# A change to a kernel

A Trainium2 kernel in Tile for eight cores. Each change is traced through the code before it is run; then its result is given, and at the end why.

## The inputs

From the reference program:

~~~python
kernel_name = 'mk_decoder_postln_d1_seqx_r8_08af9e'
~~~

The reference program's inputs, by name, type and shape, before any split over the cores:

~~~text
x: bfloat16 [2, 256, 512]
ctx_4096: bfloat16 [2, 512, 512]
L0_attn_A_log: bfloat16 [512, 16]
L0_attn_D: bfloat16 [512]
L0_attn_x_proj_w: bfloat16 [48, 512]
L0_attn_dt_proj_w: bfloat16 [512, 16]
L0_attn_dt_proj_b: bfloat16 [512]
L0_xattn_Wq: bfloat16 [512, 4096]
L0_xattn_Wk: bfloat16 [512, 1024]
L0_xattn_Wv: bfloat16 [512, 1024]
L0_xattn_Wo: bfloat16 [4096, 512]
L0_xattn_q_norm_w: bfloat16 [128]
L0_xattn_k_norm_w: bfloat16 [128]
L0_ffn_W_gate: bfloat16 [512, 8]
L0_ffn_b_gate: bfloat16 [8]
L0_ffn_W_e: bfloat16 [8, 512, 512]
L0_ffn_b_e: bfloat16 [8, 512]
~~~

## The kernel

This version passes the check below. Lines that stand in the diff are not repeated here, as marked.

~~~python
from concourse import mybir
import concourse.bass as bass
BF = mybir.dt.bfloat16
FH = mybir.dt.float16
F32 = mybir.dt.float32
U32 = mybir.dt.uint32
I32 = mybir.dt.int32
ET = mybir.EngineType
ACT = mybir.ActivationFunctionType
ALU = mybir.AluOpType
RG = [list(range(8))]
def input_shard_spec():
    quad = ("core_b", "hbm")
    return {
        "x": ("core_a", None, None),
        "ctx_4096": ("core_a", None, None),
        "L0_attn_A_log": (quad, None),
        "L0_attn_D": (quad,),
        "L0_attn_dt_proj_w": (quad, None),
        "L0_attn_dt_proj_b": (quad,),
        "L0_xattn_Wq": (None, quad),
        "L0_xattn_Wk": (None, quad),
# ... lines 23 to 89 stand in the diff
        P.memset(mean1b[:], 1.0 / 512)
# ... lines 91 to 99 stand in the diff
        P.affine_select(out=drow[:], in_=drow[:], pattern=[[-32, 4], [0, 128]], compare_op=ALU.is_equal,
                        fill=0.0, base=0, channel_multiplier=1)
        sel = sb([128, 2, 2, 2, 16], FH, "sel")
        P.memset(sel[:], 0.0)
        idv = identh[:].rearrange("p (b r t) -> p b r t", b=2, r=4)
        selv = sb([128, 2, 16], FH, "selv")
        P.tensor_add(selv[:], idv[:, :, 0], idv[:, :, 1])
        P.tensor_add(selv[:], selv[:], idv[:, :, 2])
        for hh in range(2):
# ... lines 109 to 357 stand in the diff
                        dn = wrk.tile([128, 1], F32, name="dn")
                        S.activation(pq[:], f_ps[:, 0:768], ACT.Exp, bias=nm[:], accum_out=dn[:])
# ... lines 360 to 417 stand in the diff
        V.max(top[:], lg[:])
        msk = sb([128, 8], F32, "msk")
        V.tensor_scalar(msk[:], lg[:], top[:, 1:2], 0.5, ALU.is_ge, ALU.mult)
        mj = sb([128, 4], F32, "mj")
# ... lines 422 to 441 stand in the diff
        o = sb([64, 512], BF, "o")
        layer_norm(r_ps, o, "b")
        gat = sb([128, 4, 512], BF, "gat")
        with tc.collective(replica_groups=RG, shared_outs=[gat[:]], sems=1) as cc:
            (recv,) = cc.sems
            cc.remote_dma_broadcast_einops(gat[:], o[:], remote_sem=recv, repeat="R (h t) f -> S (R t) h f",
                                           sizes={"h": 4})
            cc.wait_inc(recv, 16, acquire=[gat[:]])
        SY.dma_start(out=outs[0].rearrange("b (h p) d -> p (b h) d", p=128), in_=gat[:])
~~~

## The check

Each version is built for the chip and then run in the instruction-level simulator with its race detector on. The run must end, and the outputs must be finite and agree with the reference within bounds. A version can fail by a data race, a semaphore race, a deadlock, NaN or inf, wrong values, a read of memory that it has not written, or a refusal by the build. The simulator fills memory that was never written with NaN and refuses most reads of bytes that still belong to an earlier tile. Tile gives a tile its slot at its first write; tiles of one tag take their slots in the order in which the code first writes them, while other ready work may be reordered; a deadlock over slots is found when the kernel is built. The race detector takes semaphore waits and drains, with what follows from them, as order. Queue order serves between TensorE's matmuls and transposes, except in the row-tile case below; on another engine it does not order a compute instruction's write after an earlier compute instruction's read, whatever the distance. It also counts as data races, when nothing orders them, two engines on one PSUM bank and 32-partition quadrant, reads included; two matmuls from different row tiles of one tiling mode into one bank and quadrant; and two Pool instructions in which different Q7 cores both read or both write the same 16 partitions, the cores being counted from each operand's start partition. A wait on an engine's compute instruction covers its earlier compute instructions. Most reads of SBUF or PSUM bytes last written under another tensor's name are refused, padding included.

## Change 1, to the kernel above

~~~diff
--- before.py
+++ after.py
@@ -23,67 +23,179 @@
         "L0_xattn_Wv": (None, quad),
         "L0_xattn_Wo": (quad, None),
     }
+BANK = 2048
+LIMIT = 3600.0
 def kernel(tc, ins, outs):
     nc = tc.nc
     V, S, P, T, SY = nc.vector, nc.scalar, nc.gpsimd, nc.tensor, nc.sync
     with tc.sbuf_pool(name="cst", bufs=1) as cst, tc.sbuf_pool(name="wrk", bufs=2) as wrk, \
-            tc.psum_pool(name="psa", bufs=2) as psa, tc.psum_pool(name="psb", bufs=4) as psb:
-        def A2(name, dt=F32):
-            return psa.tile([128, 1024], dt, name=name, tag="a")
-        def B1(name, shape=(128, 512), dt=F32):
-            return psb.tile(list(shape), dt, name=name, tag="b")
+            tc.psum_pool(name="ps", bufs=1) as ps:
+        def bank(name, first, n=1, shape=(128, 512), dt=F32):
+            return ps.tile(list(shape), dt, name=name, tag="bank%d_%d" % (first, n), bufs=n, offset=first * BANK)
+        def misc(name, shape=(128, 512), dt=F32):
+            return bank(name, 6, 2, shape, dt)
         def sb(shape, dt, name):
             return cst.tile(list(shape), dt, name=name)
+        def after(dma, ins_):
+            tc.add_manual_dep(dma.ins, ins_.ins.name,
+                              mybir.DependencyInfo(mybir.DependencyClass.Sync, mybir.DependencyReason.DATA),
+                              reason="load order")
         S.preload_act_table_set("natural_log_exp_and_others")
         pid = V.partition_id()
         x_sb = sb([128, 2, 512], BF, "x_sb")
-        SY.dma_start(out=x_sb[:], in_=ins["x"][0].rearrange("(t p) d -> p t d", p=128))
+        for t in range(2):
+            SY.dma_start(out=x_sb[:, t], in_=ins["x"][0, t * 128:(t + 1) * 128, :])
+        dtw = sb([128, 16], BF, "dtw")
+        SY.dma_start(out=dtw[:], in_=ins["L0_attn_dt_proj_w"][:, :])
         xpw = sb([48, 512], BF, "xpw")
-        S.dma_start(out=xpw[:], in_=ins["L0_attn_x_proj_w"][:, :])
-        dtw = sb([128, 17], BF, "dtw")
-        S.dma_start(out=dtw[:, 0:16], in_=ins["L0_attn_dt_proj_w"][:, :])
-        S.dma_start(out=dtw[:, 16:17], in_=ins["L0_attn_dt_proj_b"][:].unsqueeze(1))
+        SY.dma_start(out=xpw[:], in_=ins["L0_attn_x_proj_w"][:, :])
         alog = sb([128, 16], BF, "alog")
-        S.dma_start(out=alog[:], in_=ins["L0_attn_A_log"][:, :])
+        SY.dma_start(out=alog[:], in_=ins["L0_attn_A_log"][:, :])
+        dtb = sb([1, 128], BF, "dtb")
+        SY.dma_start(out=dtb[:], in_=ins["L0_attn_dt_proj_b"][:].unsqueeze(0))
         dvec = sb([128, 1], BF, "dvec")
-        S.dma_start(out=dvec[:], in_=ins["L0_attn_D"][:].unsqueeze(1))
+        SY.dma_start(out=dvec[:], in_=ins["L0_attn_D"][:].unsqueeze(1))
+        qnw = sb([128, 1], BF, "qnw")
+        SY.dma_start(out=qnw[:], in_=ins["L0_xattn_q_norm_w"][:].unsqueeze(1))
+        knw = sb([128, 1], BF, "knw")
+        SY.dma_start(out=knw[:], in_=ins["L0_xattn_k_norm_w"][:].unsqueeze(1))
         ctx = sb([128, 4, 512], BF, "ctx")
         SY.dma_start(out=ctx[:], in_=ins["ctx_4096"][0].rearrange("(t p) d -> p t d", p=128))
         wk = sb([128, 4, 256], BF, "wk")
         SY.dma_start(out=wk[:], in_=ins["L0_xattn_Wk"].rearrange("(k p) c -> p k c", p=128))
         wv = sb([128, 4, 256], BF, "wv")
         SY.dma_start(out=wv[:], in_=ins["L0_xattn_Wv"].rearrange("(k p) c -> p k c", p=128))
-        qnw = sb([128, 1], BF, "qnw")
-        SY.dma_start(out=qnw[:], in_=ins["L0_xattn_q_norm_w"][:].unsqueeze(1))
-        knw = sb([128, 1], BF, "knw")
-        SY.dma_start(out=knw[:], in_=ins["L0_xattn_k_norm_w"][:].unsqueeze(1))
         wq = sb([128, 4, 1024], BF, "wq")
         SY.dma_start(out=wq[:], in_=ins["L0_xattn_Wq"].rearrange("(k p) c -> p k c", p=128))
         wo = sb([128, 8, 512], BF, "wo")
-        SY.dma_start(out=wo[:], in_=ins["L0_xattn_Wo"].rearrange("(h p) c -> p h c", p=128))
         wg = sb([128, 4, 8], BF, "wg")
-        SY.dma_start(out=wg[:], in_=ins["L0_ffn_W_gate"].rearrange("(k p) e -> p k e", p=128))
         bg = sb([1, 8], BF, "bg")
-        SY.dma_start(out=bg[:], in_=ins["L0_ffn_b_gate"][:].unsqueeze(0))
         be = sb([1, 8, 512], BF, "be")
-        SY.dma_start(out=be[:], in_=ins["L0_ffn_b_e"][:, :].unsqueeze(0))
         we = sb([128, 8, 4, 512], BF, "we")
         ident = sb([128, 128], BF, "ident")
         P.memset(ident[:], 1.0)
         P.affine_select(out=ident[:], in_=ident[:], pattern=[[-1, 128]], compare_op=ALU.is_equal,
                         fill=0.0, base=0, channel_multiplier=1)
+        onesb = sb([128, 256], BF, "onesb")
+        V.memset(onesb[:], 1.0)
         identh = sb([128, 128], FH, "identh")
-        P.tensor_copy(identh[:], ident[:])
-        identq = sb([128, 128], FH, "identq")
-        P.tensor_scalar_mul(identq[:], ident[:], 0.25)
+        V.tensor_copy(identh[:], ident[:])
+        eps5 = sb([128, 1], F32, "eps5")
+        V.memset(eps5[:], 1e-5)
+        eps6 = sb([128, 1], F32, "eps6")
+        V.memset(eps6[:], 1e-6)
         fold = sb([128, 256], FH, "fold")
         P.memset(fold[:], 1.0)
         P.affine_select(out=fold[:], in_=fold[:], pattern=[[-16, 256]], compare_op=ALU.is_ge,
                         fill=0.0, base=2048, channel_multiplier=1)
         P.affine_select(out=fold[:], in_=fold[:], pattern=[[16, 256]], compare_op=ALU.is_ge,
                         fill=0.0, base=15 - 2048, channel_multiplier=-1)
-        onesb = sb([128, 128], BF, "onesb")
-        P.memset(onesb[:], 1.0)
+        xT_ps = bank("xT_ps", 0, 1, (128, 4, 256), BF)
+        xT = sb([128, 4, 256], BF, "xT")
+        for t in range(2):
+            for k in range(4):
+                T.transpose(xT_ps[:, k, t * 128:(t + 1) * 128], x_sb[:, t, k * 128:(k + 1) * 128], ident[:])
+        V.tensor_copy(xT[:, 0:2], xT_ps[:, 0:2])
+        S.copy(xT[:, 2:4], xT_ps[:, 2:4])
+        dtwT_ps = bank("dtwT_ps", 2, 1, (16, 128), BF)
+        T.transpose(dtwT_ps[:], dtw[:], ident[:])
+        dtwT = sb([16, 128], BF, "dtwT")
+        S.copy(dtwT[:], dtwT_ps[:])
+        w2_ps = bank("w2_ps", 3, 1, (128, 4, 128))
+        for k in range(4):
+            T.matmul(w2_ps[:, k, :], lhsT=xpw[0:16, k * 128:(k + 1) * 128], rhs=dtwT[:], start=True, stop=True)
+        w2 = sb([128, 4, 128], FH, "w2")
+        S.copy(w2[:], w2_ps[:])
+        wp_ps = bank("wp_ps", 1, 1, (128, 4, 48), BF)
+        for k in range(4):
+            T.transpose(wp_ps[:, k, :], xpw[:, k * 128:(k + 1) * 128], ident[0:48, 0:48])
+        z_ps = bank("z_ps", 5, 1, (128, 256))
+        T.matmul(z_ps[:], lhsT=dtb[:], rhs=onesb[0:1, :], start=True, stop=False)
+        for k in range(4):
+            T.matmul(z_ps[:], lhsT=w2[:, k, :], rhs=xT[:, k, :], start=False, stop=k == 3)
+        za = sb([128, 256], F32, "za")
+        S.activation(za[:], z_ps[:], ACT.Abs)
+        S.activation(za[:], za[:], ACT.Exp, scale=-1.0)
+        S.activation(za[:], za[:], ACT.Ln, bias=1.0)
+        dt = sb([128, 256], FH, "dt")
+        V.scalar_tensor_tensor(dt[:], z_ps[:], 0.0, za[:], ALU.max, ALU.add)
+        xo = sb([128, 256], BF, "xo")
+        V.tensor_copy(xo[:], xT[:, bass.ds(pid % 4, 1), :].rearrange("p a f -> p (a f)"))
+        u = sb([128, 256], FH, "u")
+        V.tensor_tensor(u[:], dt[:], xo[:], ALU.mult)
+        wB = sb([128, 4, 8, 16], BF, "wB")
+        V.tensor_copy(wB[:], wp_ps[:, :, 16:32].unsqueeze(2).to_broadcast([128, 4, 8, 16]))
+        wC = sb([128, 4, 8, 16], BF, "wC")
+        V.tensor_copy(wC[:], wp_ps[:, :, 32:48].unsqueeze(2).to_broadcast([128, 4, 8, 16]))
+        amat = sb([128, 16], F32, "amat")
+        S.activation(amat[:], alog[:], ACT.Exp)
+        amh = sb([128, 16], FH, "amh")
+        V.tensor_scalar_mul(amh[:], amat[:], -1.0)
+        ea = sb([128, 128, 16], FH, "ea")
+        for c in range(4):
+            V.tensor_tensor(ea[:, c * 32:(c + 1) * 32, :],
+                            identh[:, c * 32:(c + 1) * 32].unsqueeze(2).to_broadcast([128, 32, 16]),
+                            amh[:].unsqueeze(1).to_broadcast([128, 32, 16]), ALU.mult)
+        bc_ps = bank("bc_ps", 4, 1, (128, 2, 256))
+        for i, w in enumerate((wB, wC)):
+            for k in range(4):
+                T.matmul(bc_ps[:, i, :], lhsT=w[:, k].rearrange("p a b -> p (a b)"), rhs=xT[:, k, :],
+                         start=k == 0, stop=k == 3)
+        bcs = sb([128, 2, 256], FH, "bcs")
+        S.copy(bcs[:], bc_ps[:])
+        d1 = sb([128, 1], F32, "d1")
+        V.tensor_scalar_add(d1[:], dvec[:], 1.0)
+        sg, gates = [], []
+        prev = None
+        for hf in range(2):
+            tsl = slice(hf * 128, hf * 128 + 128)
+            y_ps = bank("y_ps", 4, 1, (128, 128))
+            cur = []
+            for c in range(2):
+                da_ps = ps.tile([128, 1024], F32, name="da_ps", tag="da", bufs=1, offset=0)
+                ub_ps = ps.tile([128, 1024], F32, name="ub_ps", tag="ub", bufs=1, offset=2 * BANK)
+                for q in range(8):
+                    g = c * 8 + q
+                    T.matmul(da_ps[:, q * 128:(q + 1) * 128],
+                             lhsT=ea[:, g * 8:(g + 1) * 8, :].rearrange("p a b -> p (a b)"), rhs=dt[:, tsl],
+                             start=True, stop=True)
+                for q in range(8):
+                    g = c * 8 + q
+                    T.matmul(ub_ps[:, q * 128:(q + 1) * 128],
+                             lhsT=identh[:, g * 8:(g + 1) * 8].unsqueeze(2).to_broadcast([128, 8, 16]), rhs=u[:, tsl],
+                             start=True, stop=True)
+                da = sb([128, 8, 130], F32, "da%d%d" % (hf, c))
+                P.memset(da[:, :, 0:2], 0.0)
+                S.activation(da[:, :, 2:130], da_ps[:].rearrange("p (a b) -> p a b", a=8), ACT.Exp)
+                ub = sb([128, 8, 130], FH, "ub%d%d" % (hf, c))
+                if prev is None:
+                    P.memset(ub[:, :, 0:2], 0.0)
+                else:
+                    P.memset(ub[:, :, 0:1], 0.0)
+                    P.tensor_copy(ub[:, :, 1:2], prev[c][:, :, 129:130])
+                us = wrk.tile([128, 8, 128], FH, name="us")
+                S.copy(us[:].rearrange("p a b -> p (a b)"), ub_ps[:])
+                eng = V if (hf == 0 and c == 0) else P
+                eng.tensor_tensor(ub[:, :, 2:130], us[:], bcs[:, 0:1, tsl].to_broadcast([128, 8, 128]), ALU.mult)
+                h = sb([128, 8, 130], FH, "h%d%d" % (hf, c))
+                V.tensor_tensor_scan(h[:].rearrange("p a b -> p (a b)"), da[:].rearrange("p a b -> p (a b)"),
+                                     ub[:].rearrange("p a b -> p (a b)"), 0.0, ALU.mult, ALU.add)
+                hc = wrk.tile([128, 8, 128], FH, name="hc")
+                V.tensor_tensor(hc[:], h[:, :, 2:130], bcs[:, 1:2, tsl].to_broadcast([128, 8, 128]), ALU.mult)
+                for q in range(8):
+                    g = c * 8 + q
+                    T.matmul(y_ps[:], lhsT=fold[:, 128 - g * 8:256 - g * 8], rhs=hc[:, q, :],
+                             start=g == 0, stop=g == 15)
+                cur.append(h)
+            prev = cur
+            s_own = sb([128, 128], FH, "s_own%d" % hf)
+            V.scalar_tensor_tensor(s_own[:], xo[:, tsl], d1[:], y_ps[:], ALU.mult, ALU.add)
+            g1 = sb([128, 8, 128], FH, "sg%d" % hf)
+            with tc.collective(replica_groups=RG, shared_outs=[g1[:]], sems=1) as cc:
+                (recv,) = cc.sems
+                cc.remote_dma_broadcast_einops(g1[:], s_own[:], remote_sem=recv, repeat="R p f -> S p R f")
+                cc.wait_inc(recv, 16, acquire=[g1[:]])
+            sg.append(g1)
         mean1 = sb([128, 128], FH, "mean1")
         P.memset(mean1[:], 1.0 / 512)
         mean1b = sb([128, 128], BF, "mean1b")
@@ -91,9 +203,9 @@
         qcol = sb([128, 15], BF, "qcol")
         P.memset(qcol[:], 0.0)
         P.memset(qcol[:, 7:8], 1.0 / 128)
-        qrow = sb([8, 8, 128], FH, "qrow")
+        qrow = sb([4, 4, 128], FH, "qrow")
         P.memset(qrow[:], 1.0)
-        P.affine_select(out=qrow[:], in_=qrow[:], pattern=[[-1, 8], [0, 128]], compare_op=ALU.is_equal,
+        P.affine_select(out=qrow[:], in_=qrow[:], pattern=[[-1, 4], [0, 128]], compare_op=ALU.is_equal,
                         fill=0.0, base=0, channel_multiplier=1)
         drow = sb([128, 4, 128], BF, "drow")
         P.memset(drow[:], 1.0)
@@ -109,249 +221,195 @@
             P.tensor_add(sel[:, hh, :, hh, :], selv[:], idv[:, :, 3])
         stk = sb([128, 64], FH, "stk")
         P.tensor_add(stk[:], identh[:, 0:64], identh[:, 64:128])
-        eps5 = sb([128, 1], F32, "eps5")
-        P.memset(eps5[:], 1e-5)
-        eps6 = sb([128, 1], F32, "eps6")
-        P.memset(eps6[:], 1e-6)
-        xT_ps = B1("xT_ps", (128, 4, 256), BF)
-        for t in range(2):
-            for k in range(4):
-                T.transpose(xT_ps[:, k, t * 128:(t + 1) * 128], x_sb[:, t, k * 128:(k + 1) * 128], ident[:])
-        xT = sb([128, 4, 256], BF, "xT")
-        V.tensor_copy(xT[:], xT_ps[:])
-        xo = sb([128, 256], BF, "xo")
-        V.tensor_copy(xo[:], xT[:, bass.ds(pid % 4, 1), :].rearrange("p a f -> p (a f)"))
-        wp_ps = B1("wp_ps", (128, 4, 48), BF)
-        for k in range(4):
-            T.transpose(wp_ps[:, k, :], xpw[:, k * 128:(k + 1) * 128], ident[0:48, 0:48])
-        wdt = sb([128, 4, 16], BF, "wdt")
-        S.copy(wdt[:], wp_ps[:, :, 0:16])
-        wB = sb([128, 4, 8, 16], BF, "wB")
-        V.tensor_copy(wB[:], wp_ps[:, :, 16:32].unsqueeze(2).to_broadcast([128, 4, 8, 16]))
-        wC = sb([128, 4, 8, 16], BF, "wC")
-        V.tensor_copy(wC[:], wp_ps[:, :, 32:48].unsqueeze(2).to_broadcast([128, 4, 8, 16]))
-        dtwT_ps = B1("dtwT_ps", (17, 128), BF)
-        T.transpose(dtwT_ps[:], dtw[:], ident[:])
-        dtwT = sb([17, 128], BF, "dtwT")
-        S.copy(dtwT[:], dtwT_ps[:])
-        din_ps = B1("din_ps", (16, 256))
-        for k in range(4):
-            T.matmul(din_ps[:], lhsT=wdt[:, k, :], rhs=xT[:, k, :], start=k == 0, stop=k == 3)
-        din = sb([17, 256], FH, "din")
-        P.memset(din[:], 1.0)
-        V.tensor_copy(din[0:16, :], din_ps[:])
-        z_ps = B1("z_ps", (128, 256))
-        T.matmul(z_ps[:], lhsT=dtwT[:], rhs=din[:], start=True, stop=True)
-        amat = sb([128, 16], F32, "amat")
-        S.activation(amat[:], alog[:], ACT.Exp)
-        ea = sb([128, 128, 16], FH, "ea")
-        V.scalar_tensor_tensor(ea[:], ident[:].unsqueeze(2).to_broadcast([128, 128, 16]), -1.0,
-                               amat[:].unsqueeze(1).to_broadcast([128, 128, 16]), ALU.mult, ALU.mult)
-        e1 = sb([128, 128, 16], FH, "e1")
-        V.tensor_copy(e1[:], ident[:].unsqueeze(2).to_broadcast([128, 128, 16]))
-        bc_ps = B1("bc_ps", (128, 2, 256))
-        for i, w in enumerate((wB, wC)):
-            for k in range(4):
-                T.matmul(bc_ps[:, i, :], lhsT=w[:, k].rearrange("p a b -> p (a b)"), rhs=xT[:, k, :],
-                         start=k == 0, stop=k == 3)
-        bcs = sb([128, 2, 256], FH, "bcs")
-        S.copy(bcs[:], bc_ps[:])
-        za = sb([128, 256], F32, "za")
-        S.activation(za[:], z_ps[:], ACT.Abs)
-        S.activation(za[:], za[:], ACT.Exp, scale=-1.0)
-        S.activation(za[:], za[:], ACT.Ln, bias=1.0)
-        dt = sb([128, 256], FH, "dt")
-        V.scalar_tensor_tensor(dt[:], z_ps[:], 0.0, za[:], ALU.max, ALU.add)
-        u = sb([128, 256], FH, "u")
-        V.tensor_tensor(u[:], dt[:], xo[:], ALU.mult)
-        y_ps = B1("y_ps", (128, 256))
-        for c in range(4):
-            da_ps = A2("da_ps")
-            ub_ps = A2("ub_ps")
-            for q in range(4):
-                g = c * 4 + q
-                sl = slice(q * 256, (q + 1) * 256)
-                T.matmul(da_ps[:, sl], lhsT=ea[:, g * 8:(g + 1) * 8, :].rearrange("p a b -> p (a b)"), rhs=dt[:],
-                         start=True, stop=True)
-                T.matmul(ub_ps[:, sl], lhsT=e1[:, g * 8:(g + 1) * 8, :].rearrange("p a b -> p (a b)"), rhs=u[:],
-                         start=True, stop=True)
-            da = wrk.tile([128, 4, 256], F32, name="da")
-            S.activation(da[:].rearrange("p a b -> p (a b)"), da_ps[:], ACT.Exp)
-            P.memset(da[:, :, 0:1], 0.0)
-            ub = wrk.tile([128, 4, 256], FH, name="ub")
-            S.copy(ub[:].rearrange("p a b -> p (a b)"), ub_ps[:])
-            V.tensor_tensor(ub[:], ub[:], bcs[:, 0:1, :].to_broadcast([128, 4, 256]), ALU.mult)
-            h = wrk.tile([128, 4, 256], FH, name="h")
-            V.tensor_tensor_scan(h[:].rearrange("p a b -> p (a b)"), da[:].rearrange("p a b -> p (a b)"),
-                                 ub[:].rearrange("p a b -> p (a b)"), 0.0, ALU.mult, ALU.add)
-            hc = wrk.tile([128, 4, 256], FH, name="hc")
-            V.tensor_tensor(hc[:], h[:], bcs[:, 1:2, :].to_broadcast([128, 4, 256]), ALU.mult)
-            for q in range(4):
-                g = c * 4 + q
-                T.matmul(y_ps[:], lhsT=fold[:, 128 - g * 8:256 - g * 8], rhs=hc[:, q, :],
-                         start=g == 0, stop=g == 15)
-        d1 = sb([128, 1], F32, "d1")
-        V.tensor_scalar_add(d1[:], dvec[:], 1.0)
-        s_own = sb([128, 256], FH, "s_own")
-        V.scalar_tensor_tensor(s_own[:], xo[:], d1[:], y_ps[:], ALU.mult, ALU.add)
-        sg = sb([128, 8, 256], FH, "sg")
-        with tc.collective(replica_groups=RG, shared_outs=[sg[:]], sems=1) as cc:
-            (recv,) = cc.sems
-            cc.remote_dma_broadcast_einops(sg[:], s_own[:], remote_sem=recv, repeat="R p f -> S p R f")
-            cc.wait_inc(recv, 16, acquire=[sg[:]])
+        wqk = sb([128, 1], F32, "wqk")
+        P.tensor_tensor(wqk[:], qnw[:], knw[:], ALU.mult)
+        wsq = sb([128, 1], F32, "wsq")
+        P.tensor_tensor(wsq[:], wqk[:], wqk[:], ALU.mult)
+        P.tensor_scalar_mul(wqk[:], wqk[:], 128 ** -0.5)
+        identf = sb([128, 128], F32, "identf")
+        P.tensor_copy(identf[:], ident[:])
+        wb = sb([128, 128], F32, "wb")
+        P.tensor_copy(wb[:], wsq[:].to_broadcast([128, 128]))
+        wm_ps = misc("wm_ps", (128, 128))
+        T.matmul(wm_ps[:], lhsT=wb[:], rhs=identf[:], start=True, stop=True)
+        wm = sb([128, 1], F32, "wm")
+        V.reduce_max(wm[:], wm_ps[:], axis=mybir.AxisListType.X)
+        gate = sb([128, 1], F32, "gate")
+        V.tensor_scalar(gate[:], wm[:], LIMIT / 128, None, ALU.is_le)
+        unsafe = sb([1, 1], I32, "unsafe")
+        V.tensor_scalar(unsafe[:], wm[0:1, :], LIMIT / 128, None, ALU.is_gt)
+        uns = nc.values_load(unsafe[:], engines=(ET.PE, ET.Activation, ET.DVE), min_val=0, max_val=1)
         cT = sb([128, 4, 512], BF, "cT")
         for k in range(4):
-            cT_ps = B1("cT_ps", (128, 512), BF)
+            cT_ps = misc("cT_ps", (128, 512), BF)
             for t in range(4):
                 T.transpose(cT_ps[:, t * 128:(t + 1) * 128], ctx[:, t, k * 128:(k + 1) * 128], ident[:])
-            V.tensor_copy(cT[:, k, :], cT_ps[:])
-        wqk = sb([128, 1], F32, "wqk")
-        V.tensor_scalar(wqk[:], qnw[:], knw[:], 128 ** -0.5, ALU.mult, ALU.mult)
+            S.copy(cT[:, k, :], cT_ps[:])
         kT = sb([128, 2, 768], FH, "kT")
         ksq = sb([128, 2, 768], BF, "ksq")
         vv = sb([128, 6, 256], BF, "vv")
-        def keys_values(src, nt, off):
-            n = nt * 128
-            for j in range(2):
-                k_ps = B1("k_ps")
-                for k in range(4):
-                    T.matmul(k_ps[:, 0:n], lhsT=wk[:, k, j * 128:(j + 1) * 128], rhs=src[:, k, :],
-                             start=k == 0, stop=k == 3)
-                S.activation(ksq[:, j, off:off + n], k_ps[:, 0:n], ACT.Square)
+        rk = sb([128, 2, 6], F32, "rk")
+        def keys(src, j, off, n, on_v):
+            k_ps = misc("k_ps")
+            for k in range(4):
+                T.matmul(k_ps[:, 0:n], lhsT=wk[:, k, j * 128:(j + 1) * 128], rhs=src[:, k, :],
+                         start=k == 0, stop=k == 3)
+            S.activation(ksq[:, j, off:off + n], k_ps[:, 0:n], ACT.Square)
+            if on_v:
                 V.tensor_scalar_mul(kT[:, j, off:off + n], k_ps[:, 0:n], wqk[:])
-            for t in range(nt):
-                v_ps = B1("v_ps", (128, 256))
-                for k in range(4):
-                    T.matmul(v_ps[:], lhsT=src[:, k, t * 128:(t + 1) * 128], rhs=wv[:, k, :],
-                             start=k == 0, stop=k == 3)
-                V.tensor_copy(vv[:, off // 128 + t, :], v_ps[:])
-        def key_norms(i0, i1, name):
+            else:
+                S.mul(kT[:, j, off:off + n], k_ps[:, 0:n], wqk[:])
+        def key_norms(i0, i1):
             n = i1 - i0
-            ks = psb.tile([128, 2, n], F32, name="ks_" + name, tag="b")
+            ks = misc("ks_ps", (128, 2, n))
             for j in range(2):
                 for i in range(i0, i1):
                     T.matmul(ks[:, j, i - i0:i - i0 + 1], lhsT=ksq[:, j, i * 128:(i + 1) * 128],
                              rhs=qcol[:, 7:8], start=True, stop=True)
-            r = sb([128, 2, n], F32, "rk_" + name)
+            r = wrk.tile([128, 2, n], F32, name="rk_t")
             S.activation(r[:], ks[:], ACT.Ln, bias=eps6[:])
             S.activation(r[:], r[:], ACT.Exp, scale=-0.5)
-            return r
-        w2 = sb([128, 1], F32, "w2")
-        V.tensor_scalar(w2[:], wqk[:], wqk[:], 128.0 * 128.0, ALU.mult, ALU.mult)
-        w2b = sb([128, 128], F32, "w2b")
-        V.tensor_copy(w2b[:], w2[:].to_broadcast([128, 128]))
-        w2_ps = B1("w2_ps", (128, 128))
-        identf = sb([128, 128], F32, "identf")
-        P.tensor_copy(identf[:], ident[:])
-        T.matmul(w2_ps[:], lhsT=w2b[:], rhs=identf[:], start=True, stop=True)
-        wm = sb([128, 1], F32, "wm")
-        V.reduce_max(wm[:], w2_ps[:], axis=mybir.AxisListType.X)
-        gate = sb([128, 1], F32, "gate")
-        V.tensor_scalar(gate[:], wm[:], 3600.0, None, ALU.is_le)
-        unsafe = sb([1, 1], I32, "unsafe")
-        V.tensor_scalar(unsafe[:], wm[0:1, :], 3600.0, None, ALU.is_gt)
-        uns = nc.values_load(unsafe[:], engines=(ET.PE, ET.Activation, ET.DVE), min_val=0, max_val=1)
-        keys_values(cT, 4, 0)
-        rk_c = key_norms(0, 4, "c")
-        V.tensor_scalar_mul(rk_c[:], rk_c[:], gate[:])
-        s4 = sb([128, 4, 256], FH, "s4")
-        V.tensor_copy(s4[:], sg[:, bass.ds((pid // 4) * 4, 4), :])
-        ssq = sb([128, 4, 256], BF, "ssq")
-        S.activation(ssq[:], s4[:], ACT.Square)
-        st_ps = B1("st_ps", (128, 2, 256))
-        for k in range(4):
-            T.matmul(st_ps[:, 0, :], lhsT=mean1[:], rhs=s4[:, k, :], start=k == 0, stop=k == 3)
-        for k in range(4):
-            T.matmul(st_ps[:, 1, :], lhsT=mean1b[:], rhs=ssq[:, k, :], start=k == 0, stop=k == 3)
-        mu = sb([128, 256], F32, "mu")
-        S.copy(mu[:], st_ps[:, 0, :])
-        var = sb([128, 256], F32, "var")
-        V.tensor_tensor(var[:], mu[:], mu[:], ALU.mult)
-        V.tensor_tensor(var[:], st_ps[:, 1, :], var[:], ALU.subtract)
-        V.tensor_scalar_max(var[:], var[:], 0.0)
-        rs = sb([128, 256], F32, "rs")
-        S.activation(rs[:], var[:], ACT.Ln, bias=eps5[:])
-        S.activation(rs[:], rs[:], ACT.Exp, scale=-0.5)
-        xc = sb([128, 4, 256], F32, "xc")
-        V.tensor_tensor(xc[:], s4[:], mu[:].unsqueeze(1).to_broadcast([128, 4, 256]), ALU.subtract)
-        x1 = sb([128, 4, 256], FH, "x1")
-        V.tensor_tensor(x1[:], xc[:], rs[:].unsqueeze(1).to_broadcast([128, 4, 256]), ALU.mult)
-        qs = sb([128, 8, 256], FH, "qs")
-        qsq = sb([128, 8, 256], BF, "qsq")
-        for i in range(4):
-            q_ps = B1("q_ps", (128, 2, 256))
-            for hh in range(2):
-                for k in range(4):
-                    T.matmul(q_ps[:, hh, :], lhsT=wq[:, k, (2 * i + hh) * 128:(2 * i + hh + 1) * 128],
-                             rhs=x1[:, k, :], start=k == 0, stop=k == 3)
-            S.activation(qsq[:, 2 * i:2 * i + 2, :], q_ps[:], ACT.Square)
-            V.tensor_copy(qs[:, 2 * i:2 * i + 2, :], q_ps[:])
-        qn_ps = B1("qn_ps", (8, 256))
-        for hq in range(8):
-            T.matmul(qn_ps[:], lhsT=qcol[:, 7 - hq:15 - hq], rhs=qsq[:, hq, :], start=hq == 0, stop=hq == 7)
-        qn = sb([8, 256], F32, "qn")
-        S.activation(qn[:], qn_ps[:], ACT.Ln, bias=eps6[0:8, :])
-        rq = sb([8, 256], FH, "rq")
-        S.activation(rq[:], qn[:], ACT.Exp, scale=-0.5)
-        qh = sb([128, 8, 256], FH, "qh")
-        for i in range(4):
-            rq_ps = B1("rq_ps", (128, 2, 256))
-            for hh in range(2):
-                T.matmul(rq_ps[:, hh, :], lhsT=qrow[:, 2 * i + hh, :], rhs=rq[:], start=True, stop=True)
-            V.tensor_tensor(qh[:, 2 * i:2 * i + 2, :], qs[:, 2 * i:2 * i + 2, :], rq_ps[:], ALU.mult)
-        keys_values(x1, 2, 512)
-        rk_l = key_norms(4, 6, "l")
-        V.tensor_scalar_mul(rk_l[:], rk_l[:], gate[:])
-        oT = sb([128, 8, 256], FH, "oT")
+            P.tensor_scalar_mul(rk[:, :, i0:i1], r[:], gate[:])
         for j in range(2):
-            o_ps = [B1("o_ps"), B1("o_ps")]
-            den = B1("den", (128, 256))
-            for i in range(6):
-                s_ps = A2("s_ps")
-                for hf in range(2):
-                    T.matmul(s_ps[:, hf * 512:(hf + 1) * 512], lhsT=kT[:, j, i * 128:(i + 1) * 128],
-                             rhs=qh[:, 4 * j + 2 * hf:4 * j + 2 * hf + 2, :].rearrange("p a b -> p (a b)"),
-                             start=True, stop=True)
-                pt = wrk.tile([128, 1024], BF, name="pt", bufs=3)
-                sc = rk_c[:, j, i:i + 1] if i < 4 else rk_l[:, j, i - 4:i - 3]
-                S.activation(pt[:], s_ps[:], ACT.Exp, scale=sc)
-                for hf in range(2):
-                    T.matmul(o_ps[hf][:], lhsT=vv[:, i, j * 128:(j + 1) * 128], rhs=pt[:, hf * 512:(hf + 1) * 512],
+            keys(cT, j, 0, 512, False)
+        key_norms(0, 4)
+        for t in range(4):
+            v_ps = misc("v_ps", (128, 256))
+            for k in range(4):
+                T.matmul(v_ps[:], lhsT=cT[:, k, t * 128:(t + 1) * 128], rhs=wv[:, k, :], start=k == 0, stop=k == 3)
+            S.copy(vv[:, t, :], v_ps[:])
+        own = sb([128, 4, 2, 2, 16], FH, "own")
+        qh = sb([128, 2, 2, 4, 128], FH, "qh")
+        def post(hf):
+            s4 = sb([128, 4, 128], FH, "s4_%d" % hf)
+            cp = V.tensor_copy(s4[:], sg[hf][:, bass.ds((pid // 4) * 4, 4), :])
+            ssq = wrk.tile([128, 4, 128], BF, name="ssq")
+            V.tensor_tensor(ssq[:], s4[:], s4[:], ALU.mult)
+            st_ps = misc("st_ps", (128, 2, 128))
+            for k in range(4):
+                T.matmul(st_ps[:, 0, :], lhsT=mean1[:], rhs=s4[:, k, :], start=k == 0, stop=k == 3)
+            for k in range(4):
+                T.matmul(st_ps[:, 1, :], lhsT=mean1b[:], rhs=ssq[:, k, :], start=k == 0, stop=k == 3)
+            mu = wrk.tile([128, 128], FH, name="mu")
+            S.copy(mu[:], st_ps[:, 0, :])
+            m2 = wrk.tile([128, 128], F32, name="m2")
+            S.activation(m2[:], st_ps[:, 0, :], ACT.Square)
+            xc = wrk.tile([128, 4, 128], FH, name="xc")
+            V.tensor_tensor(xc[:], s4[:], mu[:].unsqueeze(1).to_broadcast([128, 4, 128]), ALU.subtract)
+            var = wrk.tile([128, 128], F32, name="var")
+            V.tensor_tensor(var[:], st_ps[:, 1, :], m2[:], ALU.subtract)
+            V.tensor_scalar_max(var[:], var[:], 0.0)
+            S.activation(var[:], var[:], ACT.Ln, bias=eps5[:])
+            rs = wrk.tile([128, 128], FH, name="rs")
+            S.activation(rs[:], var[:], ACT.Exp, scale=-0.5)
+            x1 = sb([128, 4, 128], FH, "x1_%d" % hf)
+            V.tensor_tensor(x1[:], xc[:], rs[:].unsqueeze(1).to_broadcast([128, 4, 128]), ALU.mult)
+            for j in range(2):
+                q_ps = misc("q_ps", (128, 4, 128))
+                for hh in range(4):
+                    for k in range(4):
+                        T.matmul(q_ps[:, hh, :], lhsT=wq[:, k, (4 * j + hh) * 128:(4 * j + hh + 1) * 128],
+                                 rhs=x1[:, k, :], start=k == 0, stop=k == 3)
+                qsq = wrk.tile([128, 4, 128], BF, name="qsq")
+                S.activation(qsq[:], q_ps[:], ACT.Square)
+                qs = wrk.tile([128, 4, 128], FH, name="qs")
+                V.tensor_copy(qs[:], q_ps[:])
+                qn_ps = misc("qn_ps", (4, 128))
+                for hh in range(4):
+                    T.matmul(qn_ps[:], lhsT=qcol[:, 7 - hh:11 - hh], rhs=qsq[:, hh, :], start=hh == 0, stop=hh == 3)
+                qn = wrk.tile([4, 128], F32, name="qn")
+                S.activation(qn[:], qn_ps[:], ACT.Ln, bias=eps6[0:4, :])
+                rq = wrk.tile([4, 128], FH, name="rq")
+                S.activation(rq[:], qn[:], ACT.Exp, scale=-0.5)
+                rq_ps = misc("rq_ps", (128, 4, 128))
+                for hh in range(4):
+                    T.matmul(rq_ps[:, hh, :], lhsT=qrow[:, hh, :], rhs=rq[:], start=True, stop=True)
+                V.tensor_tensor(qh[:, hf, j], qs[:], rq_ps[:], ALU.mult)
+            for j in range(2):
+                keys(x1, j, 512 + hf * 128, 128, True)
+            key_norms(4 + hf, 5 + hf)
+            v_ps = misc("v_ps", (128, 256))
+            for k in range(4):
+                T.matmul(v_ps[:], lhsT=x1[:, k, :], rhs=wv[:, k, :], start=k == 0, stop=k == 3)
+            V.tensor_copy(vv[:, 4 + hf, :], v_ps[:])
+            sv = sg[hf][:].rearrange("p (b k) t -> p k b t", b=2)
+            P.tensor_copy(own[:, :, :, hf, :], sv[:, :, :, bass.ds(P.partition_id() * 16, 16)])
+            return cp
+        oT = sb([128, 2, 8, 128], FH, "oT")
+        acc = {}
+        def attend(hf, j, tiles):
+            if (hf, j) not in acc:
+                acc[hf, j] = (bank("o_ps", 2, 2), bank("den", 4, 2, (128, 128)))
+            o_ps, den = acc[hf, j]
+            for i in tiles:
+                s_ps = bank("s_ps", 0, 2)
+                T.matmul(s_ps[:], lhsT=kT[:, j, i * 128:(i + 1) * 128],
+                         rhs=qh[:, hf, j].rearrange("p a b -> p (a b)"), start=True, stop=True)
+                pt = wrk.tile([128, 512], BF, name="pt", bufs=4)
+                S.activation(pt[:], s_ps[:], ACT.Exp, scale=rk[:, j, i:i + 1])
+                T.matmul(o_ps[:], lhsT=vv[:, i, j * 128:(j + 1) * 128], rhs=pt[:], start=i == 0, stop=i == 5)
+                for hh in range(4):
+                    T.matmul(den[32 * hh:32 * hh + 32, :], lhsT=onesb[:, 0:32], rhs=pt[:, hh * 128:(hh + 1) * 128],
                              start=i == 0, stop=i == 5)
-                for hh in range(4):
-                    T.matmul(den[32 * hh:32 * hh + 32, :], lhsT=onesb[:, 0:32], rhs=pt[:, hh * 256:(hh + 1) * 256],
-                             start=i == 0, stop=i == 5)
-            rd = wrk.tile([128, 256], F32, name="rd")
+        def finish(hf, j):
+            o_ps, den = acc[hf, j]
+            ou = wrk.tile([128, 512], F32, name="ou")
+            V.tensor_copy(ou[:], o_ps[:])
+            rd = wrk.tile([128, 128], F32, name="rd")
             V.reciprocal(rd[:], den[:])
-            rhi = wrk.tile([128, 256], BF, name="rhi")
+            rhi = wrk.tile([128, 128], BF, name="rhi")
             V.tensor_copy(rhi[:], rd[:])
-            rlo = wrk.tile([128, 256], BF, name="rlo")
+            rlo = wrk.tile([128, 128], BF, name="rlo")
             V.tensor_tensor(rlo[:], rd[:], rhi[:], ALU.subtract)
-            rb_ps = A2("rb_ps")
+            rb_ps = misc("rb_ps")
             for hh in range(4):
-                T.matmul(rb_ps[:, hh * 256:(hh + 1) * 256], lhsT=drow[:, hh, :], rhs=rhi[:], start=True, stop=False)
-                T.matmul(rb_ps[:, hh * 256:(hh + 1) * 256], lhsT=drow[:, hh, :], rhs=rlo[:], start=False, stop=True)
-            rb = wrk.tile([128, 1024], F32, name="rb")
-            S.copy(rb[:], rb_ps[:])
-            for hf in range(2):
-                V.tensor_tensor(oT[:, 4 * j + 2 * hf:4 * j + 2 * hf + 2, :].rearrange("p a b -> p (a b)"),
-                                o_ps[hf][:], rb[:, hf * 512:(hf + 1) * 512], ALU.mult)
+                T.matmul(rb_ps[:, hh * 128:(hh + 1) * 128], lhsT=drow[:, hh, :], rhs=rhi[:], start=True, stop=False)
+                T.matmul(rb_ps[:, hh * 128:(hh + 1) * 128], lhsT=drow[:, hh, :], rhs=rlo[:], start=False, stop=True)
+            V.tensor_tensor(oT[:, hf, 4 * j:4 * j + 4, :].rearrange("p a b -> p (a b)"), ou[:], rb_ps[:], ALU.mult)
+        part = sb([128, 2, 512], FH, "part")
+        def project(hf, on_v):
+            w_ps = misc("w_ps")
+            for hq in range(8):
+                T.matmul(w_ps[:], lhsT=oT[:, hf, hq, :], rhs=wo[:, hq, :], start=hq == 0, stop=hq == 7)
+            if on_v:
+                V.tensor_copy(part[:, hf, :], w_ps[:])
+            else:
+                S.copy(part[:, hf, :], w_ps[:])
+        cp0 = post(0)
+        for j in range(2):
+            attend(0, j, range(0, 5))
+        cp1 = post(1)
+        for j in range(2):
+            attend(0, j, range(5, 6))
+            finish(0, j)
+        for j in range(2):
+            attend(1, j, range(0, 6))
+            finish(1, j)
+        project(0, True)
+        project(1, False)
+        def later(dma, dep):
+            after(dma, dep)
+        later(SY.dma_start(out=wo[:], in_=ins["L0_xattn_Wo"].rearrange("(h p) c -> p h c", p=128)), cp0)
+        for e in range(8):
+            later(SY.dma_start(out=we[:, e], in_=ins["L0_ffn_W_e"][e].rearrange("(k p) h -> p k h", p=128)), cp1)
+        later(SY.dma_start(out=wg[:], in_=ins["L0_ffn_W_gate"].rearrange("(k p) e -> p k e", p=128)), cp0)
+        later(SY.dma_start(out=bg[:], in_=ins["L0_ffn_b_gate"][:].unsqueeze(0)), cp0)
+        later(SY.dma_start(out=be[:], in_=ins["L0_ffn_b_e"][:, :].unsqueeze(0)), cp0)
         with tc.If(uns > 0):
             for j in range(2):
                 rkb = wrk.tile([128, 768], F32, name="rkb", bufs=1)
-                kk_ps = A2("kk_ps")
                 for a, b in ((0, 512), (512, 768)):
-                    T.matmul(kk_ps[:, a:b], lhsT=mean1b[:], rhs=ksq[:, j, a:b], start=True, stop=True)
-                S.activation(rkb[:], kk_ps[:, 0:768], ACT.Ln, scale=4.0, bias=eps6[:])
+                    kk_ps = misc("kk_ps")
+                    T.matmul(kk_ps[:, 0:b - a], lhsT=mean1b[:], rhs=ksq[:, j, a:b], start=True, stop=True)
+                    S.activation(rkb[:, a:b], kk_ps[:, 0:b - a], ACT.Ln, scale=4.0, bias=eps6[:])
                 S.activation(rkb[:], rkb[:], ACT.Exp, scale=-0.5)
                 kh = wrk.tile([128, 768], FH, name="kh", bufs=1)
                 V.tensor_tensor(kh[:], kT[:, j, :], rkb[:], ALU.mult)
-                for hq in range(4 * j, 4 * j + 4):
+                for hq in range(4):
                     for t in range(2):
-                        f_ps = A2("fs_ps")
+                        f_ps = ps.tile([128, 1024], F32, name="fs_ps", tag="da", bufs=1, offset=0)
                         for a, b in ((0, 512), (512, 768)):
-                            T.matmul(f_ps[:, a:b], lhsT=qh[:, hq, t * 128:(t + 1) * 128], rhs=kh[:, a:b],
-                                     start=True, stop=True)
+                            T.matmul(f_ps[:, a:b], lhsT=qh[:, t, j, hq, :], rhs=kh[:, a:b], start=True, stop=True)
                         nm = wrk.tile([128, 1], F32, name="nm")
                         V.reduce_max(nm[:], f_ps[:, 0:768], axis=mybir.AxisListType.X, negate=True)
                         pq = wrk.tile([128, 768], F32, name="pq", bufs=1)
@@ -360,58 +418,53 @@
                         V.reciprocal(dn[:], dn[:])
                         pb = wrk.tile([128, 768], BF, name="pb", bufs=1)
                         V.tensor_scalar_mul(pb[:], pq[:], dn[:])
-                        pT_ps = B1("pT_ps", (128, 768), BF)
+                        pT_ps = misc("pT_ps", (128, 768), BF)
                         for i in range(6):
                             T.transpose(pT_ps[:, i * 128:(i + 1) * 128], pb[:, i * 128:(i + 1) * 128], ident[:])
                         pT = wrk.tile([128, 768], BF, name="pT", bufs=1)
                         V.tensor_copy(pT[:], pT_ps[:])
-                        fo_ps = B1("fo_ps", (128, 128))
+                        fo_ps = misc("fo_ps", (128, 128))
                         for i in range(6):
                             T.matmul(fo_ps[:], lhsT=vv[:, i, j * 128:(j + 1) * 128], rhs=pT[:, i * 128:(i + 1) * 128],
                                      start=i == 0, stop=i == 5)
-                        V.tensor_copy(oT[:, hq, t * 128:(t + 1) * 128], fo_ps[:])
-        part = sb([128, 2, 512], FH, "part")
-        for t in range(2):
-            w_ps = B1("w_ps")
-            for hq in range(8):
-                T.matmul(w_ps[:], lhsT=oT[:, hq, t * 128:(t + 1) * 128], rhs=wo[:, hq, :], start=hq == 0, stop=False)
-            for k in range(4):
-                T.matmul(w_ps[:, k * 128:(k + 1) * 128], lhsT=x1[:, k, t * 128:(t + 1) * 128], rhs=identq[:],
-                         start=False, stop=k == 3)
-            if t == 0:
-                V.tensor_copy(part[:, t, :], w_ps[:])
-            else:
-                S.copy(part[:, t, :], w_ps[:])
+                        V.tensor_copy(oT[:, t, 4 * j + hq, :], fo_ps[:])
+            project(0, True)
+            project(1, False)
         rec = sb([128, 2, 512], FH, "rec")
         with tc.collective(replica_groups=RG, shared_outs=[rec[:]], sems=1) as cc:
             (recv,) = cc.sems
             cc.remote_dma_broadcast_einops(rec[:], part[:], remote_sem=recv, rearrange="R (S t) h f -> S (R t) h f")
             cc.wait_inc(recv, 16, acquire=[rec[:]])
-        for e in range(8):
-            SY.dma_start(out=we[:, e], in_=ins["L0_ffn_W_e"][e].rearrange("(k p) h -> p k h", p=128))
-        def layer_norm(ps, out, name):
+        def layer_norm(src, out, name):
             st = sb([64, 6], F32, "st_" + name)
-            V.bn_stats(st[:], ps[:])
+            V.bn_stats(st[:], src[:])
             mv = sb([64, 2], F32, "mv_" + name)
             V.bn_aggr(mv[:], st[:])
             r = sb([64, 1], F32, "r_" + name)
             S.activation(r[:], mv[:, 1:2], ACT.Ln, bias=eps5[0:64, :])
             S.activation(r[:], r[:], ACT.Exp, scale=-0.5)
-            V.tensor_scalar(out[:], ps[:], mv[:, 0:1], r[:], ALU.subtract, ALU.mult)
-        t_ps = B1("t_ps", (64, 512))
+            V.tensor_scalar(out[:], src[:], mv[:, 0:1], r[:], ALU.subtract, ALU.mult)
+        xr_ps = bank("xr_ps", 4, 1, (64, 512), FH)
+        for k in range(4):
+            T.transpose(xr_ps[:, k * 128:(k + 1) * 128], own[:, k].rearrange("p a b c -> p (a b c)"), identh[:])
+        xr = sb([64, 512], FH, "xr")
+        layer_norm(xr_ps, xr, "r")
+        t_ps = bank("t_ps", 5, 1, (64, 512))
+        T.matmul(t_ps[:], lhsT=identh[0:64, 0:64], rhs=xr[:], start=True, stop=False)
         for t in range(2):
-            T.matmul(t_ps[:], lhsT=sel[:, t].rearrange("p a b c -> p (a b c)"), rhs=rec[:, t, :], start=t == 0, stop=t == 1)
+            T.matmul(t_ps[:], lhsT=sel[:, t].rearrange("p a b c -> p (a b c)"), rhs=rec[:, t, :],
+                     start=False, stop=t == 1)
         x2 = sb([64, 512], FH, "x2")
         layer_norm(t_ps, x2, "a")
-        x2T_ps = B1("x2T_ps", (128, 4, 64), FH)
+        x2T_ps = misc("x2T_ps", (128, 4, 64), FH)
         for k in range(4):
             T.transpose(x2T_ps[:, k, :], x2[:, k * 128:(k + 1) * 128], identh[0:64, 0:64])
         x2T = sb([128, 4, 2, 64], FH, "x2T")
         V.tensor_copy(x2T[:], x2T_ps[:].unsqueeze(2).to_broadcast([128, 4, 2, 64]))
-        lg_ps = B1("lg_ps", (128, 8))
+        lg_ps = misc("lg_ps", (128, 8))
         for k in range(4):
             T.matmul(lg_ps[:], lhsT=x2T[:, k].rearrange("p a b -> p (a b)"), rhs=wg[:, k, :], start=k == 0, stop=False)
-        T.matmul(lg_ps[:], lhsT=onesb[0:1, :], rhs=bg[:], start=False, stop=True)
+        T.matmul(lg_ps[:], lhsT=onesb[0:1, 0:128], rhs=bg[:], start=False, stop=True)
         lg = sb([128, 8], F32, "lg")
         V.tensor_copy(lg[:], lg_ps[:])
         top = sb([128, 8], F32, "top")
@@ -422,20 +475,21 @@
         V.tensor_copy(mj[0:64, :], msk[0:64, 0:8:2])
         V.tensor_copy(mj[64:128, :], msk[64:128, 1:8:2])
         fa = sb([128, 4, 512], FH, "fa")
+        f_ps = [bank("f_ps%d" % j, j) for j in range(4)]
         for j in range(4):
-            f_ps = B1("f_ps")
             for c in range(2):
-                T.matmul(f_ps[64 * c:64 * c + 64, :], lhsT=onesb[0:1, 0:64], rhs=be[:, 2 * j + c, :],
+                T.matmul(f_ps[j][64 * c:64 * c + 64, :], lhsT=onesb[0:1, 0:64], rhs=be[:, 2 * j + c, :],
                          start=True, stop=False)
+        for j in range(4):
             for k in range(4):
                 for c in range(2):
-                    T.matmul(f_ps[64 * c:64 * c + 64, :], lhsT=x2T[:, k, c, :], rhs=we[:, 2 * j + c, k, :],
+                    T.matmul(f_ps[j][64 * c:64 * c + 64, :], lhsT=x2T[:, k, c, :], rhs=we[:, 2 * j + c, k, :],
                              start=False, stop=k == 3)
             if j % 2:
-                V.tensor_scalar(fa[:, j, :], f_ps[:], 0.0, mj[:, j:j + 1], ALU.max, ALU.mult)
+                V.tensor_scalar(fa[:, j, :], f_ps[j][:], 0.0, mj[:, j:j + 1], ALU.max, ALU.mult)
             else:
-                S.activation(fa[:, j, :], f_ps[:], ACT.Relu, scale=mj[:, j:j + 1])
-        r_ps = B1("r_ps", (64, 512))
+                S.activation(fa[:, j, :], f_ps[j][:], ACT.Relu, scale=mj[:, j:j + 1])
+        r_ps = misc("r_ps", (64, 512))
         T.matmul(r_ps[:], lhsT=identh[0:64, 0:64], rhs=x2[:], start=True, stop=False)
         for j in range(4):
             T.matmul(r_ps[:], lhsT=stk[:], rhs=fa[:, j, :], start=False, stop=j == 3)
~~~

### Trace

1. Hunks in order.
- Hunk 1: constants; pools become `ps` with `bank(...)` at fixed offsets, tags such as "bank6_2"; loads move to `SY`; the loads of `wo`, `wg`, `bg`, `be` leave the top; the scan runs in two 128-token halves, each with a collective into `sg0`/`sg1`.
- Hunk 2: `qrow` becomes [4, 4, 128].
- Hunk 3: the old front end goes; keys, `post`, `attend`, `finish`, `project` become functions; late loads use `later(...)`; the If is rewritten.
- Hunk 4: fallback tiles, an extra `project` pair in the If, a residual through `own`/`xr`, `t_ps` started by an identity matmul.
- Hunk 5: `f_ps` becomes four tiles in banks 0 to 3; `r_ps` uses misc.

2. First banks. `xT_ps` bank 0: 4*256*2 = 2048 bytes. `dtwT_ps` is bank 2, `w2_ps` bank 3 (4*128*4 = 2048), `wp_ps` bank 1, `z_ps` bank 5, `bc_ps` bank 4 (2048). `da_ps` is 4096 bytes at offset 0 (banks 0, 1), `ub_ps` banks 2, 3. Each earlier tile has its readers written before the overlapping tile's first matmul: `S.copy(w2[:], w2_ps[:])` precedes `ub_ps`, and the `wB`, `wC` copies of `wp_ps` precede `da_ps`. Nothing here needs a later tile to finish first, so a cycle is not visible.

3. `z_ps` accumulation: `lhsT=dtb[:]` [1, 128] with `onesb[0:1, :]` [1, 256] starts the bank; four `w2` matmuls follow with start=False, last stop=True at k=3. The clear is on the first matmul. Both `dtb` and `onesb` are written above. Closes.

4. Does the scan carry state across halves? Row layout is 130 columns: da columns 0:2 are 0, ub column 0 is 0, column 1 is `prev[c][:, :, 129:130]` in half 1. State at column 1 becomes 0*state + carry, then columns 2 to 129 hold 128 tokens. The matching `h` is kept under "h00" and "h01", each its own tile. In half 0 both columns are zero. The values are right.

5. `y_ps` bank 4 in hf=0: matmuls g=0 to 15, start at 0, stop at 15, over two c trips. `bc_ps` also lived in bank 4, and `S.copy(bcs[:], bc_ps[:])` is written before. The second `y_ps` follows `s_own0`'s read. No second group opens in that bank. Closes.

6. `post(hf)`: misc slots are banks 6 and 7. `st_ps` stays alive through `V.tensor_tensor(var[:], st_ps[:, 1, :], ...)`, before `q_ps`. `q_ps` (read by the `qsq` and `qs` ops), `qn_ps`, `rq_ps` are each read before two further tiles are needed. `st_ps` rows are two groups in one bank, the first finished at k=3 before the second starts; the clear affects bits only, so data stays. `qrow[:, hh, :]` is [4, 128] with `rq` [4, 128]; `qcol[:, 7 - hh:11 - hh]` gives 4 columns with the one at hh. Shapes agree.

7. `attend`: `o_ps` tag "bank2_2" two buffers, `den` "bank4_2" two. Tiles (0,0) and (0,1) take both and stay open across `post(1)`, which uses only misc. `finish(0, 0)` and `finish(0, 1)` are written before `attend(1, 0, ...)`, so the third allocation has a release ahead of it. Accumulation starts at i=0 and stops at i=5 per tile. `den` has four column tiles of 32 partitions, one quadrant each, so their clears are separate. Closes.

8. `project(hf, on_v)` reads `rhs=wo[:, hq, :]`. Which line writes `wo` before? At the top only `wo = sb([128, 8, 512], BF, "wo")` remains; the diff removes `SY.dma_start(out=wo[:], ...)` there. The code order in the body is:
 - `cp0 = post(0)`, attends, `cp1 = post(1)`, finishes;
 - `project(0, True)`
 - `project(1, False)`
 - `def later(dma, dep)`
 - `later(SY.dma_start(out=wo[:], in_=ins["L0_xattn_Wo"]...), cp0)`.
 The only printed write of `wo` is thus after sixteen matmuls that read it: hq = 0..7 for hf=0, again for hf=1.

9. Could Tile put the DMA first all the same? Dependencies come from the access history in traced order: the matmul's read precedes the write, so the DMA becomes a write after a read and must wait for the matmuls. The manual dependency only adds an order of the DMA after `cp0`; it gives the matmuls no wait on the DMA. `wo` is in a bufs=1 pool with its own tag, and no earlier tile lends it valid data under that name. So the matmuls read 8192 bytes per partition never written, which the simulator holds as NaN.

10. Might the project calls inside `tc.If(uns > 0)` repair this? They come after the load and write `part` again, but only when `unsafe` is 1, and the first reads have already occurred. Nor does a branch skip the first pair: they stand outside the If. The suspicion stands.

11. Remaining loads. `we`, `wg`, `bg`, `be` are written before the router and expert matmuls, which come after the If. `cp0` and `cp1` are instructions returned by `post`, defined before use. These close.

12. Residual: `xr_ps` [64, 512] FH takes 1024 bytes in bank 4; transposes of `own[:, k]` [128, 64] give [64, 128], an even contiguous run. `t_ps` starts in bank 5 with the identity matmul, then two `sel` matmuls; the old quarter-scaled `identq` term is gone, so the residual enters once. `f_ps` j=0..3 occupies banks 0 to 3, with one 64-partition half per c, so each `first_mm` clears its own quadrants. No fault.

13. `finish` reads `ou` from SBUF and `rb_ps` from PSUM, a single PSUM input; `var` has `st_ps` and SBUF `m2`. Legal.

14. Ranking: the read of `wo` before its only load is certain on every schedule, since the load is ordered behind the reads. It may show as NaN in `part`, or as a build complaint about a tile without a slot, but its nature is a read of unwritten memory, and that read is met before any NaN output. The forecast is a failure by reading `wo` before it is written.

Verdict before the run: it reads memory that it has not written, or goes out of bounds (chance of passing: 4 in 100).

### Result

The version was refused by the build.

~~~text
AssertionError: matmul: the stationary operand (lhsT) lowers to [[128, 128], [1, 8], [0, 16]], which must be a [K, M] pattern with exactly one free dimension (got 3 dims including the partition dim); slice or rearrange lhsT so its free dims merge (the compiler back end: "RHS AP can only have one free dimension")
~~~

## Trying a fix

The message refuses a stationary operand lowered to [[128, 128], [1, 8], [0, 16]]: 128 partitions, eight columns at step 1, then sixteen repeats at step 0. That is `lhsT=identh[:, g * 8:(g + 1) * 8].unsqueeze(2).to_broadcast([128, 8, 16])` in the `ub_ps` matmul. Steps 1 and 0 do not merge, and a stationary operand has one free dimension. The change set this off by dropping `e1`. A repair must supply 128 columns whose free dims merge into one; a materialized FH `e1`, copied once from `identh`, gives them as `ea` does. No other printed `lhsT` is a broadcast view. Steps 8 to 10 also hold: sixteen `project` matmuls read `wo` before its only load. Moving that pair below the late loads keeps the delayed loading and lets the reads wait for it.

~~~diff
--- before.py
+++ after.py
@@ -137,4 +137,6 @@
                             identh[:, c * 32:(c + 1) * 32].unsqueeze(2).to_broadcast([128, 32, 16]),
                             amh[:].unsqueeze(1).to_broadcast([128, 32, 16]), ALU.mult)
+        e1 = sb([128, 128, 16], FH, "e1")
+        V.tensor_copy(e1[:], identh[:].unsqueeze(2).to_broadcast([128, 128, 16]))
         bc_ps = bank("bc_ps", 4, 1, (128, 2, 256))
         for i, w in enumerate((wB, wC)):
@@ -163,5 +165,5 @@
                     g = c * 8 + q
                     T.matmul(ub_ps[:, q * 128:(q + 1) * 128],
-                             lhsT=identh[:, g * 8:(g + 1) * 8].unsqueeze(2).to_broadcast([128, 8, 16]), rhs=u[:, tsl],
+                             lhsT=e1[:, g * 8:(g + 1) * 8, :].rearrange("p a b -> p (a b)"), rhs=u[:, tsl],
                              start=True, stop=True)
                 da = sb([128, 8, 130], F32, "da%d%d" % (hf, c))
@@ -386,6 +388,4 @@
             attend(1, j, range(0, 6))
             finish(1, j)
-        project(0, True)
-        project(1, False)
         def later(dma, dep):
             after(dma, dep)
@@ -396,4 +396,6 @@
         later(SY.dma_start(out=bg[:], in_=ins["L0_ffn_b_gate"][:].unsqueeze(0)), cp0)
         later(SY.dma_start(out=be[:], in_=ins["L0_ffn_b_e"][:, :].unsqueeze(0)), cp0)
+        project(0, True)
+        project(1, False)
         with tc.If(uns > 0):
             for j in range(2):
~~~

The slice of `e1` merges to 128 elements at step 1, the form that `ea` already has, and `wo` is now written before every traced read. `e1` adds 4096 bytes per partition, which the SBUF total should bear. What remains is whatever the build refusal hid: the overlapping PSUM tags, the manual dependencies and the two token-half collectives have not yet run. The traced arithmetic looks sound, so a pass is more likely than not. Chance of passing: 74 in 100.

The patched version was refused by the build.

~~~text
ValueError: Not enough space for pool "wrk" with 41.1875 kb per partition, max_allocated=0 in MemoryType.SB. There was 38.8125 kb per partition left
Pool allocated at kernel.py:31
~~~

### A second try, on top of the first

The run shows the first fault gone: `e1` lowers, and a limit that it hid now shows. Pool "wrk" needs 41.1875 kb per partition and 38.8125 kb are left, a shortfall of 2.375 kb. The restored `e1` takes 128 * 16 * 2 = 4096 bytes in `cst`, so before it 42.8125 kb would have been left, enough. A repair must free at least 2.375 kb. The change gives `da` four permanent F32 tiles, 8 * 130 * 4 = 4160 bytes each, yet each is read only by the scan of its own trip; only `h` is carried on. Two rotating `wrk` slots serve: `cst` frees 16640 bytes, `wrk` grows by 8320, a net 8320 bytes. Moving `da` saves more than moving `ub` and leaves both operand layouts alone.

~~~diff
--- before.py
+++ after.py
@@ -167,5 +167,5 @@
                              lhsT=e1[:, g * 8:(g + 1) * 8, :].rearrange("p a b -> p (a b)"), rhs=u[:, tsl],
                              start=True, stop=True)
-                da = sb([128, 8, 130], F32, "da%d%d" % (hf, c))
+                da = wrk.tile([128, 8, 130], F32, name="da")
                 P.memset(da[:, :, 0:2], 0.0)
                 S.activation(da[:, :, 2:130], da_ps[:].rearrange("p (a b) -> p a b", a=8), ACT.Exp)
~~~

About 55.1 kb will be left in front of a `wrk` of about 49.3 kb, so both pools fit with 5.75 kb over. The third and fourth `da` wait for the first and second scans, which need nothing later, so no slot cycle arises; every column is rewritten before its scan. The remaining risk is in what allocation failure hid: scheduling over overlapping PSUM tags, races and numerical agreement, none of which has run yet. Chance of passing: 77 in 100.

The patched version passed the check.

The pass confirms that `e1`, the moved `project` pair and the rotating `da` together build and agree with the reference, though not on a chip. The patch cures the fault for the check. It gives up half 1's separate `da` tiles, so those two wait for half 0's scans. The `ub` tiles, likewise read only by their own scans, were another place for saving. The move of `project` was not run alone. The first forecast, "which the SBUF total should bear", was wrong.

## Why change 1 failed

Two free dims, each of count above 1, merge only if the outer step equals inner step times inner count. In the broadcast view 1 is compared with 0 × 16 = 0. In a slice of the stored `e1` the steps are 16 and 1, and 16 = 1 × 16, so they merge to [1, 128]; that copy protected the operand before the change. That one free dimension is required is the build's own rule.

The second refusal has another rule: every pool must fit in the SBUF that is left, and a `cst` tile with its own name holds its bytes for the whole kernel, while `wrk` tiles of one tag share slots. By this count the version before `e1` came back would have fitted, by 1.625 kb. The shortfall therefore came with `e1`; it was not a limit that the first refusal had hidden, as the second try puts it.

For `wo` the rule is that Tile takes dependencies in traced order, so a load written after its readers waits for them.

On a chip. The build refuses this version, so no program exists and nothing reaches a chip.

The trace in hindsight. No step visited the `ub_ps` matmul's `lhsT`. Step 1 summed the hunk up as "the scan runs in two 128-token halves" and missed that the stationary operand went from `e1` to a broadcast of `identh`. Steps 2 and 4 then covered banks and carries, and step 13 checked operands of vector instructions only. The `ea` operand in the same loop, flattened with `rearrange("p a b -> p (a b)")`, was the form to compare with.

Steps 8 to 10 found a second fault. The order is as described, but the build stopped earlier, so that failure was not run; in the patched version the `project` pair stands after the `later(...)` loads. Step 14 therefore ranked as first a fault that this build never reported.

No step added up SBUF. The change had left little room, and the first try put a 4096-byte tile back without counting it against the two pools.

To carry over. When a change replaces a stored matmul stationary operand with a broadcast view, write out the view's steps and counts and check that its free dims merge into one; when a repair stores the copy again, count its bytes against the SBUF that is left.
